# A change to a kernel

A Trainium2 kernel in raw Bass. Each change is traced through the code before it is run; then its result is given, and at the end why.

## The inputs

From the reference program:

~~~python
kernel_name = 'mk_perceiver_d1_seqx_r2_ca53b5'
~~~

The reference program's inputs, by name, type and shape:

~~~text
x: float32 [8, 64, 512]
ctx_1024: float32 [8, 1601, 512]
mask_BxS2_ik0: int32 [8, 1601]
L0_xattn_q_w: float32 [512, 512]
L0_xattn_q_b: float32 [512]
L0_xattn_k_w: float32 [512, 512]
L0_xattn_k_b: float32 [512]
L0_xattn_v_w: float32 [512, 512]
L0_xattn_v_b: float32 [512]
L0_attn_W_q: float32 [512, 512]
L0_ffn_gate_w: float32 [512, 8]
L0_ffn_gate_b: float32 [8]
L0_ffn_w1: float32 [8, 512, 2048]
L0_ffn_b1: float32 [8, 2048]
L0_ffn_w2: float32 [8, 2048, 512]
L0_ffn_b2: float32 [8, 512]
~~~

## The kernel

This version passes the check below. Parts that the changes do not touch are left out, as marked.

~~~python
from contextlib import ExitStack
import concourse.bass as bass
from concourse import mybir
ALU = mybir.AluOpType
ACT = mybir.ActivationFunctionType
AX = mybir.AxisListType
F32 = mybir.dt.float32
F32R = mybir.dt.float32r
BF16 = mybir.dt.bfloat16
I32 = mybir.dt.int32
U32 = mybir.dt.uint32
P = 128
BANK = 512
B, S, D = 8, 64, 512
LASTB = B - 1
T = B * S
TT = T // P
C = D // P
# ... lines 19 to 22 left out
KP = KT * P
KC = 400
NKC = 4
LKP = LK + LK % 2
CC = KP // NKC
# ... lines 28 to 30 left out
FC = 4
# ... lines 32 to 70 left out
MINE = slice(0, EARLY * P)
# ... lines 72 to 76 left out
FIRST_K = 2 * NKC
FIRST_C, REST_C = slice(0, C // 2), slice(C // 2, C)
# ... lines 79 to 96 left out
def count(b, last, step):
    return NW * b + FIRST_K + ITEMS[last].index(step) + 1
def keys(k):
    return slice(KC * k, KC * (k + 1) if k < NKC - 1 else LKP)
def wide(bank, k):
    return bank[:, 0:keys(k).stop - KC * k]
# ... lines 103 to 111 left out
def before_bank(b, last, step):
# ... lines 113 to 116 left out
    return NW * b + FIRST_K + max(ITEMS[0].index(RING[0][other]) + 1 - NW, q - 3)
def pt_before(j):
    last = j - PTD if j >= PTD else max(m for m in range(NPT) if m % PTD == j) - NPT
    return last + 1 + PTD
def layer(nc, x, ctxT, mask, qwT, kwT, vwT, wqT, bias3, v_b, gate_w, gate_b, w1, b1, w2, b2, out):
    with ExitStack() as top:
        def sem(name):
            return top.enter_context(nc.semaphore(name))
        def sb(stack, name, shape, dt):
            return stack.enter_context(nc.sbuf_tensor(name, shape, dt))
        x_rows = nc.dram_tensor("x_rows", (E * CAP, D), F32).ap()
        y_rows = nc.dram_tensor("y_rows", (LASTE * SLOTS, D), F32).ap()
        x_by_expert = x_rows.rearrange("(e s) d -> e s d", e=E)
        y_by_expert = y_rows.rearrange("(e s) d -> e s d", e=LASTE)
        work = [top.enter_context(nc.psum_tensor(f"work{i}", [P, BANK], F32)) for i in range(4)]
        ptp = [top.enter_context(nc.psum_tensor(f"ptp{i}", [P, BANK], F32)) for i in range(3)]
        pv = top.enter_context(nc.psum_tensor("pv", [P, BANK], F32))
        ident = sb(top, "ident", [P, P], F32)
        ones = sb(top, "ones", [P, P], F32)
        qT = sb(top, "qT", [P, C, T], F32)
        biasT = sb(top, "biasT", [P, 3 * C], F32)
        stat = sb(top, "stat", [P, 64], F32)
        rsum = sb(top, "rsum", [P, B, 8], F32)
        rtok = sb(top, "rtok", [P, TT, 16], F32)
        xs = sb(top, "xs", [P, TT, D], F32)
        hn = sb(top, "hn", [P, TT, D], F32)
        with ExitStack() as m:
            kw = [sb(m, f"kw_{n}", [P, C, D], F32R) for n in ("hi", "lo")]
            vw = [sb(m, f"vw_{n}", [P, C, D], F32R) for n in ("hi", "lo")]
            cx = [sb(m, f"cx_{n}", [P, C, KP], F32R) for n in ("hi", "lo")]
            kk = [sb(m, f"kk_{n}", [P, 2, LKP], F32R) for n in ("hi", "lo")]
            pr = sb(m, "pr", [P, 4, KP], F32)
            negmask = sb(m, "negmask", [P, LKP], BF16)
            raw = sb(m, "raw", [P, 2, C, CC], F32)
            qbd = [sb(m, f"qbd_{n}", [P, 2, P], F32R) for n in ("hi", "lo")]
            folded = sb(m, "folded", [P, 2 * P], F32)
            summed = sb(m, "summed", [P, 2 * P], F32)
            smx = sb(m, "smx", [P, 8, NKC], F32)
            nmx = sb(m, "nmx", [P, 8], F32)
# ... lines 156 to 163 stand in the diff
                qwraw = sb(m2, "qwraw", [P, C, D], F32)
            qw_lo = sb(m, "qw_lo", [P, C, D], F32R)
            kwraw = sb(m, "kwraw", [P, C, D // 2], F32)
            brow = sb(m, "brow", [3 * C, P], F32)
        with ExitStack() as m:
            hT = sb(m, "hT", [P, C, T], F32)
            gT = sb(m, "gT", [P, C, T], F32)
            gw = sb(m, "gw", [P, C, E], F32)
            gb = sb(m, "gb", [P, TT, E], F32)
            b1r = sb(m, "b1r", [P, P], F32)
            b2raw = sb(m, "b2raw", [BK, D], F32)
            b2s = sb(m, "b2s", [BK, D], F32R)
            w1raw = sb(m, "w1raw", [P, 2, C, 512], F32)
            w2raw = sb(m, "w2raw", [P, 2, FC, D], F32)
            with ExitStack() as m2:
                y_out_rows = sb(m2, "y_out_rows", [P, ST, D], F32)
                y_low_rows = sb(m2, "y_low_rows", [P, D], F32)
            ys = [sb(m, f"y_{n}", [P, ST, D], F32R) for n in ("hi", "lo")]
# ... lines 182 to 190 left out
            before = sb(m, "before", [P, P], BF16)
# ... lines 192 to 202 left out
            xrow = sb(m, "xrow", [P, ST, D], F32)
# ... lines 204 to 215 left out
            with ExitStack() as m2:
                got_rows = sb(m2, "got_rows", [P, 2, TT, D], F32)
            xn = [sb(m, f"xn_{n}", [P, TT, D], F32R) for n in ("hi", "lo")]
            w1s = [sb(m, f"w1_{n}", [P, 2, C, 512], F32R) for n in ("hi", "lo")]
            hf = sb(m, "hf", [P, FC, SLOTS], F32)
            w2s = [sb(m, f"w2_{n}", [P, 2, FC, D], F32R) for n in ("hi", "lo")]
            with ExitStack() as m2:
                pre = sb(m2, "pre", [P, TT, P], F32)
# ... lines 224 to 227 left out
        wq2 = raw[:].rearrange("p a c n -> p (a c n)")[:, 0:C * D].rearrange("p (c n) -> p c n", c=C)
        vb = hn[:, TT - 1]
        qw = [qw_hi, qw_lo]
        vwraw = pr[:, 1:3, 0:D * C // 2].rearrange("p a (b n) -> p a b n", n=D)
        ld_x, ld_b = sem("x_loaded"), sem("biases_loaded")
        ld_qw, ld_vw = sem("q_weight_loaded"), sem("v_weight_loaded")
# ... lines 234 to 239 left out
        consts = sem("constants_ready")
# ... lines 241 to 244 left out
        t_full = sem("pre_psum_full")
        t_out = sem("pre_psum_drained")
        q_hi, q_lo = sem("q_weight_hi"), sem("q_weight_lo")
        xt_lo = sem("x_turned_lo")
        w_hi, w_lo = sem("weight_hi"), sem("weight_lo")
        c_hi, c_lo = sem("context_hi"), sem("context_lo")
# ... lines 251 to 253 left out
        kv_hi = sem("keys_values_hi")
        w_free = sem("work_bank_drained")
# ... lines 256 to 264 left out
        ld2 = [sem(f"late_load{i}") for i in range(6)]
# ... lines 266 to 292 left out
        yb = ptp + [pv]
        turn_banks = [work[1], work[2], yb[2], work[3]]
        def sum_bank(last, g):
            return work[3] if last and g == 3 else pv
        def scattered(ph, e):
            return 0 if ph == 0 else 1 + E * (ph - 1) + e
        last_banks = [yb[2], yb[3], work[0], work[1]]
# ... lines 300 to 311 left out
        def _(sp):
            def load_chunk(b, k, first=False):
                if not first:
                    own(sp, c_lo, NKC * b + k - 1)
                src = ctxT[b:b + 1] if isinstance(b, int) else ctxT[bass.ds(b, 1)]
                sp.dma_start(raw[:, k % 2], src[:, :, k * CC:(k + 1) * CC].rearrange(
                    "o (c p) n -> p (o c) n", p=P)).then_inc(ld_raw[k % 2], 16)
            def load_mask(b):
                src = mask[b:b + 1, :] if isinstance(b, int) else mask[bass.ds(b, 1), :]
                sp.dma_start(pr[:, 0, 0:LK].bitcast(I32), src.broadcast_to([P, LK])).then_inc(ld_mask, 16)
            sp.dma_start(brow[:], bias3).then_inc(ld_b, 16)
            def load_kw(h):
                cols = slice(h * D // 2, (h + 1) * D // 2)
                sp.wait_ge(kw0_lo, 1)
                sp.wait_ge(w_lo, 1)
                sp.dma_start(kwraw[:], kwT[:, cols].rearrange("(c p) n -> p c n", p=P)).then_inc(ld_kw[h], 16)
            for cs, kw_sem, c_sem in ((FIRST_C, ld_kw0, ld_c0), (REST_C, ld_kw[0], ld_raw[0])):
                rows = slice(cs.start * P, cs.stop * P)
                sp.dma_start(kwraw[:, cs], kwT[rows, 0:D // 2].rearrange("(c p) n -> p c n", p=P)
                             ).then_inc(kw_sem, 16)
# ... lines 332 to 338 stand in the diff
            for a in range(2):
                sp.dma_start(vwraw[:, a], vwT[a * D // 2:(a + 1) * D // 2, :].rearrange("(b p) n -> p b n", p=P)
# ... lines 341 to 347 stand in the diff
                sp.dma_start(x_by_expert[e, T:CAP], x[0:CAP - T]).then_inc(x_init, 16)
            for b in range(LASTB):
                for k in range(NKC):
                    load_chunk(b + 1, k)
                first_rows(b)
                own(sp, pt_full, NPT * b + 3 * TPH)
                load_mask(b + 1)
            first_rows(LASTE)
            sp.wait_ge(c_lo, NKC * B)
            sp.dma_start(wq2, wqT.rearrange("(c p) n -> p c n", p=P)).then_inc(ld2[1], 16)
            sp.wait_ge(w_free, count(LASTB, 1, ("v", 1, TPH - 1)))
            sp.dma_start(b1r[:], b1.rearrange("e (k j) -> (e k) j", j=P)).then_inc(ld2[4], 16)
            sp.dma_start(gw[:], gate_w.rearrange("(c p) n -> p c n", p=P)).then_inc(ld2[2], 16)
            sp.dma_start(gb[:], gate_b.broadcast_to([P, TT * E])).then_inc(ld2[3], 16)
            for i in range(BK // E):
                sp.dma_start(b2raw[i * E:(i + 1) * E, :], b2).then_inc(ld2[5], 16)
            def load_w1(ph, e, p, first=False):
                s, n = p % 2, e + E * ph
                if not first:
                    own(sp, w1_lo, NP * n + p - 1)
                src = w1[e:e + 1] if isinstance(e, int) else w1[bass.ds(e, 1)]
                sp.dma_start(w1raw[:, s], src[:, :, p * 512:(p + 1) * 512].rearrange(
                    "o (c p) n -> p (o c) n", p=P)).then_inc(ld_w1[s], 16)
            def load_w2(ph, e, p, first=False):
                s, n = p % 2, e + E * ph
                if not first:
                    own(sp, w2_lo, NP * n + p - 1)
                src = w2[e:e + 1] if isinstance(e, int) else w2[bass.ds(e, 1)]
                sp.dma_start(w2raw[:, s], src[:, p * 512:(p + 1) * 512, :].rearrange(
                    "o (c p) n -> p (o c) n", p=P)).then_inc(ld_w2[s], 16)
            def load_x(ph, e):
                n = e + E * ph
                own(sp, xg_full, 2 * n)
                src = x_by_expert[e:e + 1] if isinstance(e, int) else x_by_expert[bass.ds(e, 1)]
                low, mid, high = ph * SLOTS, ph * SLOTS + P, (ph + 1) * SLOTS
                sp.dma_start(xrow[:, 0], src[:, low:mid, :].rearrange("o p d -> p (o d)")).then_inc(ld_xr, 16)
                sp.dma_start(xrow[0:TAIL, 1], src[:, mid:high, :].rearrange("o p d -> p (o d)")).then_inc(ld_xr, 16)
            def expert(ph, e, fresh=False, last=False):
                for p in range(NP):
# ... lines 387 to 391 left out
                    if p == 1 and not last:
                        if fresh:
                            sp.wait_ge(x_sent, 16 * 2 * TT)
# ... lines 395 to 404 left out
            def crowded_experts(ph):
                experts(ph)
                if ph == BLOCKS - 1:
                    sp.wait_ge(y_out, TT * (scattered(ph, LASTE) + 2))
            overflow(sp, crowded_experts)
            for t in range(TT):
                sp.wait_ge(y_out, TT + t + 1)
                sp.dma_start(out[t * P:(t + 1) * P, :], xs[:, t]).then_inc(stored, 16)
            sp.wait_ge(stored, 16 * TT)
        @block.gpsimd
        def _(pool):
            pool.memset(ident[:], 0.0).then_inc(consts, 1)
            pool.memset(ones[:], 1.0).then_inc(consts, 1)
            pool.wait_ge(consts, 2)
            pool.affine_select(out=ident[:], in_=ident[:], compare_op=ALU.not_equal, fill=1.0, base=0,
                               pattern=[[-1, P]], channel_multiplier=1).then_inc(consts, 1)
            for q in qbd:
                pool.memset(q[:].bitcast(F32), 0.0).then_inc(consts, 1)
            pool.memset(pr[:, :, LKP:KP], 0.0).then_inc(consts, 1)
            pool.wait_ge(consts, 6)
            def ctx_lo(b, k):
                own(pool, c_hi, NKC * b + k + 1)
# ... lines 427 to 440 stand in the diff
            pool.sem_inc(att_over, 1)
            pool.wait_ge(att_over, 4)
            pool.memset(pre[:], 0.0).then_inc(zeroed, 1)
            pool.iota(iota_e[:], pattern=[[0, TT], [1, E]], base=0, channel_multiplier=0,
                      allow_small_or_imprecise_dtypes=True).then_inc(zeroed, 1)
            pool.iota(iota_s[:], pattern=[[1, SLOTS]], base=1, channel_multiplier=0,
                      allow_small_or_imprecise_dtypes=True).then_inc(zeroed, 1)
            pool.iota(slot_id[:], pattern=[[SLOTS, BLOCKS], [P, ST]], base=1, channel_multiplier=1,
                      allow_small_or_imprecise_dtypes=True).then_inc(zeroed, 1)
            pool.wait_ge(zeroed, 4)
            pool.tensor_scalar(slot_id[TAIL:P, :, 1], slot_id[TAIL:P, :, 1], -float(TAIL), None,
                               ALU.add).then_inc(zeroed, 1)
# ... lines 453 to 460 left out
            for t in range(EARLY):
                pool.wait_ge(x_hi, t + 1)
                pool.tensor_tensor(xn[1][:, t], hn[:, t], xn[0][:, t].bitcast(F32), ALU.subtract).then_inc(x_lo, 1)
            pool.wait_ge(rows_done, 1)
            pool.wait_ge(x_init, 16 * 2 * E)
            for k in range(2):
                for t in range(TT):
                    pool.indirect_dma_start(x_rows, bass.IndirectOffsetOnAxis(ap=row_i[:, k, t:t + 1], axis=0),
                                            hn[:, t], None).then_inc(x_sent, 16)
# ... lines 470 to 482 left out
        def _(act):
            def copy(dst, src, signal):
                act.activation(dst, src, ACT.Copy).then_inc(signal, 1)
            def ctx_hi(b, k):
                act.wait_ge(ld_raw[k % 2], 16 * (2 * b + k // 2 + 1))
                copy(cx[0][:, :, k * CC:(k + 1) * CC], raw[:, k % 2], c_hi)
            def root(o, ts):
                act.wait_ge(var_done, o)
                act.activation(stat[:, 44 + ts[0]:45 + ts[-1]], stat[:, 40 + ts[0]:41 + ts[-1]],
                               ACT.Sqrt).then_inc(root_done, 1)
            def key_hi(h, j, bank):
                k, m = j // 2, j % 2
                act.activation(kk[0][:, m, keys(k)], wide(work[bank], k), ACT.Identity,
                               bias=biasT[:, C + 2 * h + m:C + 2 * h + m + 1]).then_inc(kv_hi, 1)
            def kv_item(b, last, step):
# ... lines 498 to 502 left out
                else:
                    n = min(2, KT - 2 * j)
                    src = by_pair((ptp if spare(step) else work)[bank], n)
                    dst = value_parts(vv, j, n)[0]
                    act.activation(dst[0], src[0], ACT.Copy)
                    copy(dst[1], src[1], kv_hi)
            def first_keys(js):
                for j in js:
                    act.wait_ge(w_full, j + 1)
                    key_hi(0, j, j % 4)
            act.wait_ge(consts, 2)
            act.activation(stat[:, 60:61], ones[:, 0:1], ACT.Sqrt)
            act.wait_ge(t_full, 1)
            copy(biasT[:], pv[:, 0:3 * C], t_out)
            first = slice(0, D // 2)
            act.wait_ge(ld_kw0, 16)
            copy(kw[0][:, FIRST_C, first], kwraw[:, FIRST_C], kw0_hi)
            act.wait_ge(ld_c0, 16)
            copy(cx[0][:, FIRST_C, 0:CC], raw[:, 0, FIRST_C], c0_hi)
            act.wait_ge(ld_kw[0], 16)
            copy(kw[0][:, REST_C, first], kwraw[:, REST_C], w_hi)
            act.wait_ge(ld_raw[0], 16)
            copy(cx[0][:, REST_C, 0:CC], raw[:, 0, REST_C], c_hi)
            ctx_hi(0, 1)
            act.wait_ge(t_out, 1)
# ... lines 528 to 546 stand in the diff
                act.wait_ge(t_full, C + 2 + c)
                act.activation(qT[:, c], yb[c][:], ACT.Identity, bias=biasT[:, c:c + 1]).then_inc(q_done, 1)
                if c == 1:
                    act.wait_ge(ld_kw[1], 16)
                    copy(kw[0][:, :, D // 2:D], kwraw[:], w_hi)
            def exponentials(b, r):
                act.wait_ge(nmx_done, 8 * b + r + 1)
                row = pr[:, r % 4, 0:LKP]
                total = rsum[:, b, r:r + 1] if isinstance(b, int) else rsum[:, bass.ds(b, 1), r]
                act.activation(row, row, ACT.Exp, bias=nmx[:, r:r + 1], accum_out=total).then_inc(exp_done, 1)
            def pt_item(b, j):
# ... lines 558 to 560 left out
                copy(pt[:, j % PTD, 0:n, :, 0, :],
# ... lines 562 to 569 left out
            LAST_READ = {(CC * (k + 1) - 1) // (2 * P): k for k in range(NKC)}
            def body(b, last=False):
                for step in STEPS[last]:
# ... lines 573 to 575 left out
                    if kind == "v" and a == 1 and j in LAST_READ and not last:
                        ctx_hi(b + 1, LAST_READ[j])
# ... lines 578 to 590 left out
            act.activation(stat[:, 60:61], ones[:, 0:1], ACT.Sqrt)
            def w1_part(ph, e, p, fresh=False):
# ... lines 593 to 596 left out
                copy(w1s[0][:, s], w1raw[:, s], w1_hi)
            def w2_part(ph, e, p, fresh=False):
# ... lines 599 to 602 left out
                copy(w2s[0][:, s], w2raw[:, s], w2_hi)
            def turned(k, t, bank):
                act.wait_ge(m_full, filled(f"turn{k}_{t}"))
                copy(hT[:, :, t * P:(t + 1) * P], bank[:].rearrange("p (c n) -> p c n", c=C), m_out)
            def early_query(m_):
                act.wait_ge(m_full, filled(f"q0_{m_}"))
                copy(gT[:, m_, MINE], work[m_ - 1][:, MINE], m_out)
            def tokens_hi(t):
                act.wait_ge(ln2, TT + t + 1)
                copy(xn[0][:, t], hn[:, t], x_hi)
# ... lines 613 to 616 left out
            copy(b1T[:], pv[:, 0:P], m_out)
# ... lines 618 to 625 left out
            copy(gT[:, :, EARLY * P:T], work[3][:].rearrange("p (c n) -> p c n", c=C), m_out)
# ... lines 627 to 635 left out
            def gathered(n):
                for i in range(2):
                    act.wait_ge(xg_full, 2 * n + i + 1)
                    copy(xg[:, 2 * i:2 * i + 2, 0], yb[2 + i][:, 0:2 * SLOTS].rearrange("p (c n) -> p c n", c=2), xg_hi)
            def outputs(ph, e):
# ... lines 641 to 646 left out
                for i in range(ST):
                    copy(ys[0][:, i], yb[i][:], y_hi)
# ... lines 649 to 654 left out
            def expert(ph, e, fresh=False, first=False, last=False):
                n = e + E * ph
                def low_part(p, f):
# ... lines 658 to 661 left out
                    col = 16 * e + FC * p + f
                    bias = b1T[:, col:col + 1] if isinstance(e, int) else b1T[:, bass.ds(col, 1)]
                    act.activation(hf[:, f], work[f][:, SLOTS:2 * SLOTS], ACT.Identity, bias=bias).then_inc(h_part, 1)
# ... lines 665 to 699 left out
            act.wait_ge(ld2[5], 16 * (BK // E))
            copy(b2s[:], b2raw[:], b2_hi)
# ... lines 702 to 704 left out
        def _(pe):
# ... lines 706 to 716 left out
            pe.wait_ge(consts, 3)
            pe.wait_ge(ld_b, 16)
            pe.transpose(pv[:, 0:3 * C], brow[:], ident[0:3 * C, 0:3 * C]).then_inc(t_full, 1)
            def key_item(b, h, j, bank):
                k, m = j // 2, j % 2
                if m == 0:
                    pe.wait_ge(c_lo, NKC * b + k + 1)
                products(wide(bank, k), lambda i, c: kw[i][:, c, (2 * h + m) * P:(2 * h + m + 1) * P],
                         lambda i, c: cx[i][:, c, keys(k)]).then_inc(w_full, 1)
            def value_item(h, j, bank):
                for n in range(min(2, KT - 2 * j)):
                    kt = 2 * j + n
                    last = products(bank[:, n * 2 * P:(n + 1) * 2 * P],
                                    lambda i, c: cx[i][:, c, kt * P:(kt + 1) * P],
                                    lambda i, c: vw[i][:, c, h * 2 * P:(h + 1) * 2 * P])
                last.then_inc(w_full, 1)
            def score_pair(b, last, a, k):
# ... lines 734 to 736 left out
                pe.wait_ge(w_free, before_bank(b, last, both[1]))
                for i, j in PASSES:
                    for rt in range(2):
                        rows = slice(2 * HD * rt, 2 * HD * (rt + 1))
                        ins = pe.matmul(wide(work[bank_of(last, both[rt])], k), qbd[i][rows, cc, :],
                                        kk[j][rows, cc, keys(k)], start=(i, j) == (0, 0), stop=(i, j) == (1, 0))
                        if (i, j) == (1, 0):
                            ins.then_inc(w_full, 1)
            def turn_rows_of(t, bank):
                for c in range(C):
                    last = pe.transpose(bank[:, c * P:(c + 1) * P], qT[:, c, t * P:(t + 1) * P], ident[:])
                return last
            def turn_tile(t, bank):
                for c in range(C):
                    last = pe.transpose(bank[:, c * P:(c + 1) * P], hn[:, t, c * P:(c + 1) * P], ident[:])
# ... lines 752 to 754 left out
            def item(b, last, step):
                kind, a, k = step
                bank = (ptp if spare(step) else work)[bank_of(last, step)]
# ... lines 758 to 761 left out
                if not spare(step):
                    pe.wait_ge(w_free, before_bank(b, last, step))
                elif k >= PTD:
                    pe.wait_ge(w_free, count(b, last, ("v", a, k - PTD)))
                if kind == "k":
                    key_item(b + 1 if a == 0 else b, a, k, bank)
# ... lines 768 to 775 left out
                elif kind == "q":
                    if k == 0:
                        pe.wait_ge(ld2[1], 16)
                        pe.wait_ge(w_free, count(b, last, ("n", 0, EARLY - 1)))
                    early_query(k, bank).then_inc(w_full, 1)
            READY = {(0, 0): ((kw0_hi, w_hi), (c0_hi, c_hi)), (0, 1): ((c0_lo, c_lo),), (1, 0): ((kw0_lo, w_lo),)}
            for i, j in PASSES:
                for half, cs in enumerate((FIRST_C, REST_C)):
                    for ready in READY[i, j]:
                        pe.wait_ge(ready[half], 1)
                    for m in range(2):
                        for c in range(cs.start, cs.stop):
                            first, final = c == 0 and (i, j) == PASSES[0], c == C - 1 and (i, j) == PASSES[-1]
                            last = pe.matmul(work[m][:, 0:KC], kw[i][:, c, m * P:(m + 1) * P], cx[j][:, c, 0:KC],
                                             start=first, stop=final)
                            if final:
# ... lines 792 to 804 stand in the diff
            pe.wait_ge(q_lo, 1)
            for m_ in range(C):
                products(yb[m_][:], lambda i, c: qw[i][:, c, m_ * P:(m_ + 1) * P],
                         lambda i, c: xnT[i][:, c]).then_inc(t_full, 1)
            pe.wait_ge(w_lo, 3)
            pe.sem_inc(pt_used, PTD)
            def turn(b, last, j):
                g, first = j // TPH, 2 * (j % TPH)
                pe.wait_ge(pt_lo, NPT * b + pt_before(j))
                if j % (2 * TPH) == 0:
                    pe.wait_ge(w_free, count(b, last, ("v", g // 2, TPH - 1)))
                if j % TPH == 0:
                    pe.wait_ge(exp_done, 8 * b + 2 * g + 2)
                for n in range(min(2, KT - first)):
                    for rt in range(2):
                        ins = pe.transpose(ptp[j % PTD][:, (2 * n + rt) * P:(2 * n + rt + 1) * P],
                                            pr[:, (2 * g + rt) % 4, (first + n) * P:(first + n + 1) * P], ident[:])
                ins.then_inc(pt_full, 1)
            def weigh(b, last, j):
# ... lines 824 to 828 left out
                elif first == 0:
                    pe.wait_ge(w_free, count(b, last, ITEMS[last][-1]))
# ... lines 831 to 860 left out
            def self_values(t, bank):
                pe.wait_ge(pre_done, 2 * (t + 1))
                pe.matmul(bank[:], pre[:, t], hn[:, t], start=True, stop=True).then_inc(m_full, 1)
            def logits(t):
                pe.wait_ge(m_out, copied(f"turn1_{t}"))
                bank = work[0] if t < EARLY else yb[1]
                return plain(bank[:, t * E:(t + 1) * E], lambda c: hT[:, c, t * P:(t + 1) * P], lambda c: gw[:, c])
            pe.wait_ge(w_free, count(LASTB, 1, ITEMS[1][-1]))
            early_query(1, work[0]).then_inc(m_full, 1)
# ... lines 870 to 872 left out
            pe.wait_ge(ld2[4], 16)
            pe.wait_ge(pv_free, 4 * B)
            pe.transpose(pv[:, 0:P], b1r[:], ident[:]).then_inc(m_full, 1)
            for m_ in range(2, C):
                early_query(m_, work[m_ - 1]).then_inc(m_full, 1)
# ... lines 878 to 880 left out
            for t in range(EARLY):
                self_scores(t, work[t])
# ... lines 883 to 886 left out
            for m_ in range(C):
                last = plain(work[3][:, m_ * P:(m_ + 1) * P], lambda c: wq2[:, c, m_ * P:(m_ + 1) * P],
# ... lines 889 to 896 left out
            pe.wait_ge(ld2[2], 16)
# ... lines 898 to 903 left out
            def earlier_tokens(ts, bank):
                for t in ts:
# ... lines 906 to 970 left out
            def hidden(n, p, fresh=False):
# ... lines 972 to 975 left out
                for f in range(FC):
                    if not fresh:
                        pe.wait_ge(h_sum, FC * (NP * n + p) + f - 3)
                    for c in range(C):
                        pe.matmul(work[f][:, 0:2 * SLOTS], w1s[0][:, s, c, f * P:(f + 1) * P],
                                  xg[:, c].rearrange("p i n -> p (i n)"), start=c == 0, stop=False)
                        last = pe.matmul(work[f][:, 0:SLOTS], w1s[1][:, s, c, f * P:(f + 1) * P], xg[:, c, 0],
# ... lines 983 to 1003 left out
            def biases(ts):
                pe.wait_ge(cwT_done, 1)
                pe.wait_ge(b2_lo, 1)
                for t in ts:
# ... lines 1008 to 1010 left out
            def turn_rows():
                for t in range(TT):
                    last = pe.transpose(yb[2][0:E, t * P:(t + 1) * P], place[:, t, 0:E], ident[:])
                last.then_inc(m_full, 1)
                pe.wait_ge(cw_done, 3)
                for t in range(TT):
                    last = pe.transpose(yb[3][0:BK, t * P:(t + 1) * P], cw_k[:, t], ident[:])
# ... lines 1018 to 1059 left out
        def _(dve):
            steps = [0]
            def step(ins):
                ins.then_inc(chain, 1)
                steps[0] += 1
            def join():
                dve.wait_ge(chain, steps[0])
            st = stat[:, 0:24].rearrange("p (t s) -> p t s", t=TT)
            mv = stat[:, 24:32].rearrange("p (t s) -> p t s", t=TT)
            def statistics(src, ts):
# ... lines 1070 to 1081 stand in the diff
                            lambda: dve.tensor_tensor(z, z, v, ALU.mult),
                            lambda: dve.tensor_scalar(z, z, -0.5, 1.5, ALU.mult, ALU.add),
                            lambda: dve.tensor_tensor(y, y, z, ALU.mult)):
                    step(ins())
                    join()
            def normed(src, dst, signal, t):
                dve.tensor_scalar(dst[:, t], src[:, t], mv[:, t, 0:1], stat[:, 32 + t:33 + t],
                                  ALU.subtract, ALU.mult).then_inc(signal, 1)
            def layer_norm(src, dst, signal, o, ts=range(TT)):
                norm_weights(o, ts)
                for t in ts:
                    normed(src, dst, signal, t)
            def convert_mask(b):
# ... lines 1095 to 1100 stand in the diff
            step(dve.memset(negmask[:, LK:LKP], LOWEST))
            first = slice(0, D // 2)
            for cs, kw_ready, kw_done, c_ready, c_done in ((FIRST_C, kw0_hi, kw0_lo, c0_hi, c0_lo),
                                                           (REST_C, w_hi, w_lo, c_hi, c_lo)):
                dve.wait_ge(kw_ready, 1)
                dve.tensor_tensor(kw[1][:, cs, first], kwraw[:, cs], kw[0][:, cs, first].bitcast(F32),
                                  ALU.subtract).then_inc(kw_done, 1)
# ... lines 1108 to 1128 stand in the diff
                    cols = slice((a % 2) * S, (a % 2 + 1) * S)
                    tok = slice(b * S, (b + 1) * S) if isinstance(b, int) else bass.ds(b * S, S)
                    return qT[rows, 2 * h:2 * h + 2, tok], [q[rows, :, cols] for q in qbd]
                for a in range(HPC):
                    src, (hi, lo) = parts(a)
                    dve.tensor_copy(hi, src).then_inc(qbd_done, 1)
                own(dve, qbd_done, (2 * b + h) * 2 * HPC + HPC)
                for a in range(HPC):
                    src, (hi, lo) = parts(a)
                    dve.tensor_tensor(lo, src, hi.bitcast(F32), ALU.subtract).then_inc(qbd_done, 1)
            def row_weights(ts):
                bs = slice(2 * ts.start, 2 * ts.stop)
                dve.wait_ge(exp_done, 8 * bs.stop)
                for a in range(2):
                    for odd in range(2):
                        step(dve.tensor_copy(rtok[odd * S:(odd + 1) * S, ts.start:ts.stop, a:16:2],
                                             rsum[a * S:(a + 1) * S, bs.start + odd:bs.stop:2, :]))
                join()
                step(dve.reciprocal(rtok[:, ts.start:ts.stop], rtok[:, ts.start:ts.stop]))
                join()
            def scaled(t, bank):
                return dve.tensor_tensor(hn[:, t].rearrange("p (h d) -> p h d", d=HD),
                                         bank[:].rearrange("p (h d) -> p h d", d=HD),
                                         rtok[:, t].rearrange("p (h o) -> p h o", o=1).broadcast_to([P, 16, HD]), ALU.mult)
            def residual(t):
                step(dve.tensor_tensor(xs[:, t], xs[:, t], hn[:, t], ALU.add))
                join()
                statistics(xs, [t])
            def item(b, last, step):
                kind, a, k = step
                bank = (ptp if spare(step) else work)[bank_of(last, step)]
                if kind in "kv":
                    dve.wait_ge(kv_hi, NKV * b + FIRST_K + KV[last].index(step) + 1)
                if kind == "k":
                    key_lo(a, k, bank_of(last, step))
                elif kind == "v":
# ... lines 1165 to 1167 left out
                    dve.tensor_tensor(lo[0], src[0], hi[0].bitcast(F32), ALU.subtract)
                    dve.tensor_tensor(lo[1], src[1], hi[1].bitcast(F32), ALU.subtract).then_inc(w_free, 1)
                elif kind == "a":
                    dve.wait_ge(w_full, count(b, last, step))
                    scaled(k, bank).then_inc(w_free, 1)
                elif kind == "n":
                    dve.wait_ge(w_full, count(b, last, step))
                    dve.tensor_copy(hT[:, :, k * P:(k + 1) * P], bank[:].rearrange("p (c n) -> p c n", c=C)
                                    ).then_inc(w_free, 1)
                elif kind == "q":
                    dve.wait_ge(w_full, count(b, last, step))
                    dve.tensor_copy(gT[:, k, MINE], bank[:, MINE]).then_inc(w_free, 1)
                elif kind == "s":
                    own(dve, w_full, count(b, last, step))
                    sl = keys(k)
                    dve.tensor_tensor_reduce(pr[:, a % 4, sl], wide(bank, k), negmask[:, sl], SCALE, LOWEST,
                                             ALU.add, ALU.max, smx[:, a, k:k + 1]).then_inc(w_free, 1)
                    if k == NKC - 1:
                        dve.wait_ge(w_free, count(b, last, step))
# ... lines 1187 to 1191 left out
            def pt_item(b, j):
                dve.wait_ge(pt_hi, NPT * b + j + 1)
                n = min(2, KT - 2 * (j % TPH))
                dve.tensor_tensor(pt[:, j % PTD, 0:n, :, 1, :],
                                  ptp[j % PTD][:, 0:n * 2 * P].rearrange("p (n r d) -> p n r d", n=n, r=2),
                                  pt[:, j % PTD, 0:n, :, 0, :].bitcast(F32), ALU.subtract).then_inc(pt_lo, 1)
            def group_out(b, last, g):
                own(dve, folded_done, 4 * b + g + 1)
                sums = sum_bank(last, g)
                for rt in range(2):
                    rows = slice(2 * HD * rt, 2 * HD * (rt + 1))
                    ins = dve.tensor_tensor(summed[rows], sums[rows, rt * 2 * P:(rt + 1) * 2 * P], folded[rows], ALU.add)
                ins.then_inc(pv_free, 1)
                dve.wait_ge(pv_free, 4 * b + g + 2)
                for a in range(HPC):
                    rows, cols = slice(HD * a, HD * (a + 1)), slice(S * (a % 2), S * (a % 2 + 1))
                    low = slice(P + S * (a % 2), P + S * (a % 2 + 1))
                    tok = slice(b * S, (b + 1) * S) if isinstance(b, int) else bass.ds(b * S, S)
                    ins = dve.tensor_tensor(qT[rows, g, tok], summed[rows, cols], summed[rows, low], ALU.add)
                ins.then_inc(att_rows, 1)
            def body(b, last=False):
                for step in STEPS[last]:
# ... lines 1214 to 1223 left out
                    if kind == "r":
                        dve.wait_ge(w_free, count(b, last, ("a", 0, j)))
                        dve.wait_ge(vb_done, TT)
                        residual(j)
                    if kind == "l":
                        norm_weights(2, range(EARLY))
                    if kind == "m":
                        normed(xs, hn, ln2, j)
                    if kind == "q":
                        row_weights(range(EARLY, TT))
                    if kind in "vskanq":
                        item(b, last, step)
                    if step == ("s", 3, NKC - 1):
                        query_blocks(b, 1)
                    if step == ("s", 7, NKC - 1) and not last:
# ... lines 1239 to 1256 stand in the diff
            convert_mask(0)
            dve.wait_ge(q_done, C)
            dve.sem_inc(pt_lo, PTD)
            dve.sem_inc(pv_free, 1)
            dve.wait_ge(mask_done, 1)
            for b in range(LASTB):
                body(b)
                dve.wait_ge(mask_done, b + 2)
# ... lines 1265 to 1270 left out
            layer_norm(xs, hn, ln2, 3, range(EARLY, TT))
            def w1_part(n, p):
                s = p % 2
                dve.wait_ge(w1_hi, NP * n + p + 1)
                dve.tensor_tensor(w1s[1][:, s], w1raw[:, s], w1s[0][:, s].bitcast(F32),
                                  ALU.subtract).then_inc(w1_lo, 1)
            def w2_part(n, p):
                s = p % 2
                dve.wait_ge(w2_hi, NP * n + p + 1)
                dve.tensor_tensor(w2s[1][:, s], w2raw[:, s], w2s[0][:, s].bitcast(F32),
                                  ALU.subtract).then_inc(w2_lo, 1)
            def add(t, bank):
                dve.wait_ge(m_full, filled(f"own{t}"))
                step(dve.tensor_tensor(xs[:, t], xs[:, t], bank[:], ALU.add))
                join()
                statistics(xs, [t])
            def blocks(t, bank):
                dve.wait_ge(m_full, filled(f"pre{t}"))
                for a in range(2):
                    r = slice(S * a, S * (a + 1))
# ... lines 1291 to 1293 left out
            for t in range(EARLY):
                blocks(t, work[t])
            add(0, yb[0])
            add(1, yb[3])
            add(2, yb[2])
            layer_norm(xs, hn, ln2, 4, range(EARLY))
            blocks(EARLY, yb[1])
            add(EARLY, yb[1])
            layer_norm(xs, hn, ln2, 5, range(EARLY, TT))
            def choose(ts, bank, name):
                r = slice(ts[0], ts[-1] + 1)
                dve.wait_ge(m_full, filled(name))
                step(dve.tensor_tensor(logit[:, r], bank[:, ts[0] * E:(ts[-1] + 1) * E].rearrange("p (t e) -> p t e", e=E),
                                       gb[:, r], ALU.add))
                join()
                for t in ts:
                    step(dve.max(top8[:, t], logit[:, t]))
                join()
                for t in ts:
# ... lines 1313 to 1316 left out
                for k in range(2):
                    step(dve.tensor_tensor(best[:, k, r], iota_e[:, r], idxf[:, r, k:k + 1].broadcast_to([P, len(ts), E]),
                                           ALU.is_equal))
                join()
                dve.tensor_tensor(chosen[:, r], best[:, 0, r], best[:, 1, r], ALU.add).then_inc(chosen_done, 1)
            def picks(ts, bank, name, done):
                r = slice(ts[0], ts[-1] + 1)
                dve.wait_ge(m_full, filled(name))
                dve.wait_ge(chosen_done, done)
                dve.scalar_tensor_tensor(out=place[:, r, 0:E],
                                         in0=bank[:, ts[0] * E:(ts[-1] + 1) * E].rearrange("p (t e) -> p t e", e=E),
                                         scalar=1.0, in1=chosen[:, r], op0=ALU.add, op1=ALU.mult).then_inc(place_done, 1)
                dve.wait_ge(place_done, done)
                for t in ts:
                    dve.tensor_scalar(pick[:, t], iota_s[:], place[:, t, 0:1], None, ALU.is_equal).then_inc(pick_done, 1)
            dve.wait_ge(ld2[3], 16)
            choose(range(EARLY), work[0], "logits0")
            dve.wait_ge(x_hi, TT)
            dve.tensor_tensor(xn[1][:, EARLY], hn[:, EARLY], xn[0][:, EARLY].bitcast(F32), ALU.subtract).then_inc(last_x_lo, 1)
            picks(range(EARLY), work[1], "earlier0", 1)
            choose(range(EARLY, TT), yb[1], "logits1")
            dve.tensor_tensor(wts[:, 0], top8[:, :, 1], top8[:, :, 0], ALU.subtract).then_inc(gate_diff, 1)
            picks(range(EARLY, TT), work[2], "earlier1", 2)
            dve.tensor_copy(ones_e[:], ones[0:E, :]).then_inc(placeT_done, 1)
            def gathered(n):
                for i in range(2):
                    dve.wait_ge(xg_hi, 2 * n + i + 1)
                    dve.tensor_tensor(xg[:, 2 * i:2 * i + 2, 1], yb[2 + i][:, 0:2 * SLOTS].rearrange("p (c n) -> p c n", c=2),
                                      xg[:, 2 * i:2 * i + 2, 0].bitcast(F32), ALU.subtract).then_inc(xg_lo, 1)
            def row(e):
                mine = ident[0:E, e:e + 1] if isinstance(e, int) else ident[0:E, bass.ds(e, 1)]
# ... lines 1348 to 1353 left out
            def output_rows(e):
                dve.wait_ge(y_low, e + 1)
                dve.tensor_tensor(y_out_rows[0:TAIL, 1], yb[1][0:TAIL, :], y_low_rows[0:TAIL], ALU.add).then_inc(y_sum, 1)
            def add_rows():
                dve.wait_ge(wk_done, 1)
                dve.wait_ge(got, 16 * 2 * TT)
                for k in range(2):
                    for t in range(TT):
                        step(dve.scalar_tensor_tensor(out=xs[:, t], in0=got_rows[:, k, t], scalar=wk[:, k, t:t + 1],
                                                      in1=xs[:, t], op0=ALU.mult, op1=ALU.add))
                    join()
            def outputs(o):
                for i in range(ST):
                    dve.wait_ge(y_hi, ST * o + i + 1)
                    dve.tensor_tensor(ys[1][:, i], yb[i][:], ys[0][:, i].bitcast(F32), ALU.subtract).then_inc(y_lo, 1)
            def add_outputs(o, e):
                dve.wait_ge(y_out, TT * (o + 1))
                for t in range(TT):
                    dve.wait_ge(y_put, TT * o + t + 1)
                    col = cw[:, t, e:e + 1] if isinstance(e, int) else cw[:, t, bass.ds(e, 1)]
                    src = last_banks[t] if isinstance(o, int) and o == 0 else yb[2 + t % 2]
                    dve.scalar_tensor_tensor(out=xs[:, t], in0=src[:], scalar=col, in1=xs[:, t],
                                             op0=ALU.mult, op1=ALU.add).then_inc(y_out, 1)
            def biases(ts):
                for t in ts:
                    dve.wait_ge(m_full, filled(f"b2_{t}"))
                    dve.tensor_tensor(xs[:, t], xs[:, t], yb[2 + t % 2][:], ALU.add).then_inc(y_out, 1)
            def places_and_weights():
# ... lines 1382 to 1386 left out
                dve.tensor_tensor(b2s[B_HI2], b2raw[B_HI2], b2s[B_HI2].bitcast(F32), ALU.subtract).then_inc(b2_lo, 1)
# ... lines 1388 to 1401 left out
            def expert(ph, e, fresh=False, first=False, last=False):
                n = e + E * ph
                def summed_up(p, f):
                    dve.wait_ge(h_part, FC * (NP * n + p) + f + 1)
                    dve.tensor_tensor(hf[:, f], work[f][:, 0:SLOTS], hf[:, f], ALU.add).then_inc(h_sum, 1)
# ... lines 1407 to 1491 left out
            dve.tensor_tensor(cw_k[:, :, B_LO], cw[:], cw_hi[:].bitcast(F32), ALU.subtract).then_inc(cw_done, 1)
# ... lines 1493 to 1520 left out
~~~

## The check

Each version is built for the chip and then run in the instruction-level simulator with its race detector on. The run must end, and the outputs must be finite and agree with the reference within bounds. A version can fail by a data race, a semaphore race, a deadlock, NaN or inf, wrong values, a read of memory that it has not written, or a refusal by the build. The simulator fills memory that was never written with NaN and refuses most reads of bytes that still belong to an earlier tile.

## Change 1, to the kernel above

~~~diff
--- before.py
+++ after.py
@@ -156,8 +156,6 @@
             with ExitStack() as m2:
                 vv = sb(m2, "vv", [P, KT, 2, 2, 2, 2 * HD], F32R)
                 pt = sb(m2, "pt", [P, PTD, 2, 2, 2, P], F32R)
-            with ExitStack() as m2:
-                xin = sb(m2, "xin", [P, TT, D], F32)
             qw_hi = sb(m, "qw_hi", [P, C, D], F32R)
             xnT = [sb(m, f"xnT_{n}", [P, C, T], F32R) for n in ("hi", "lo")]
             with ExitStack() as m2:
@@ -332,7 +330,7 @@
                 sp.dma_start(raw[:, 0, cs], ctxT[0:1, rows, 0:CC].rearrange("o (c p) n -> p (o c) n", p=P)
                              ).then_inc(c_sem, 16)
             load_chunk(0, 1, True)
-            sp.dma_start(xin[:], x.rearrange("(t p) d -> p t d", p=P)).then_inc(ld_x, 16)
+            sp.dma_start(xs[:], x.rearrange("(t p) d -> p t d", p=P)).then_inc(ld_x, 16)
             load_chunk(0, 2)
             load_chunk(0, 3)
             sp.dma_start(qwraw[:], qwT.rearrange("(c p) n -> p c n", p=P)).then_inc(ld_qw, 16)
@@ -341,7 +339,7 @@
                              ).then_inc(ld_vw, 16)
             load_kw(1)
             load_mask(0)
-            sp.dma_start(xs[:], x.rearrange("(t p) d -> p t d", p=P)).then_inc(ld2[0], 16)
+            sp.wait_ge(t_full, C + 1)
             sp.dma_start(vb, v_b.broadcast_to([P, D])).then_inc(ld2[0], 16)
             def first_rows(e):
                 sp.dma_start(x_by_expert[e, 0:T], x).then_inc(x_init, 16)
@@ -427,14 +425,13 @@
                 sl = slice(k * CC, (k + 1) * CC)
                 pool.tensor_tensor(cx[1][:, :, sl], raw[:, k % 2], cx[0][:, :, sl].bitcast(F32),
                                    ALU.subtract).then_inc(c_lo, 1)
-            pool.wait_ge(c_lo, 2)
-            for k in range(2, NKC):
-                ctx_lo(0, k)
+            pool.wait_ge(c_lo, NKC)
             for b in range(1, B):
                 for k in range(NKC):
                     ctx_lo(b, k)
                 if b == B // 2:
-                    pool.wait_ge(ld2[0], 32)
+                    pool.wait_ge(ld2[0], 16)
+                    pool.wait_ge(ld_x, 16)
                     for t in range(TT):
                         pool.tensor_tensor(xs[:, t], xs[:, t], vb, ALU.add).then_inc(vb_done, 1)
             pool.wait_ge(c_lo, NKC * B)
@@ -528,19 +525,19 @@
             first_keys(range(0, 2))
             ctx_hi(0, 2)
             root(1, range(TT))
+            first_keys(range(2, 4))
+            ctx_hi(0, 3)
             act.wait_ge(ln_scale, 1)
             for t in range(TT):
-                act.activation(xin[:, t], xin[:, t], ACT.Identity, bias=stat[:, 52 + t:53 + t],
+                act.activation(hn[:, t], xs[:, t], ACT.Identity, bias=stat[:, 52 + t:53 + t],
                                scale=stat[:, 32 + t:33 + t]).then_inc(ln1, 1)
-            first_keys(range(2, 3))
-            ctx_hi(0, 3)
-            first_keys(range(3, 4))
+            first_keys(range(4, 6))
+            act.wait_ge(ld_qw, 16)
+            copy(qw_hi[:], qwraw[:], q_hi)
             for c in range(C):
                 act.wait_ge(t_full, c + 2)
                 copy(xnT[0][:, c], yb[c][:], t_out)
-            act.wait_ge(ld_qw, 16)
-            copy(qw_hi[:], qwraw[:], q_hi)
-            first_keys(range(4, FIRST_K))
+            first_keys(range(6, FIRST_K))
             act.wait_ge(ld_vw, 32)
             copy(vw[0][:].rearrange("p (a b) n -> p a b n", a=2), vwraw, w_hi)
             for c in range(C):
@@ -792,13 +789,16 @@
                                 last.then_inc(w_full, 1)
             for j in range(2, 4):
                 key_item(0, 0, j, work[j])
+            for j in range(4, 6):
+                pe.wait_ge(w_free, j - 3)
+                key_item(0, 0, j, work[j % 4])
             pe.wait_ge(ln1, TT)
             pe.wait_ge(t_out, 1)
             for c in range(C):
                 for t in range(TT):
-                    last = pe.transpose(yb[c][:, t * P:(t + 1) * P], xin[:, t, c * P:(c + 1) * P], ident[:])
+                    last = pe.transpose(yb[c][:, t * P:(t + 1) * P], hn[:, t, c * P:(c + 1) * P], ident[:])
                 last.then_inc(t_full, 1)
-            for j in range(4, FIRST_K):
+            for j in range(6, FIRST_K):
                 pe.wait_ge(w_free, j - 3)
                 key_item(0, 0, j, work[j % 4])
             pe.wait_ge(xt_lo, C)
@@ -1070,12 +1070,16 @@
                 for t in ts:
                     step(dve.bn_stats(st[:, t], src[:, t]))
                 join()
-            def norm_weights(o, ts):
+            def norm_weights(o, ts, meanwhile=()):
                 for t in ts:
                     step(dve.bn_aggr(mv[:, t], st[:, t]))
                 join()
                 v, root, y, z = (stat[:, c + ts[0]:c + 1 + ts[-1]] for c in (40, 44, 32, 48))
                 dve.tensor_scalar(v, mv[:, ts[0]:ts[-1] + 1, 1], EPS, None, ALU.add).then_inc(var_done, 1)
+                for j in meanwhile:
+                    first_key(j)
+                if meanwhile:
+                    first_ctx_lo(2)
                 dve.wait_ge(root_done, o)
                 for ins in (lambda: dve.reciprocal(y, root),
                             lambda: dve.tensor_tensor(z, y, y, ALU.mult),
@@ -1095,6 +1099,13 @@
                 dve.wait_ge(ld_mask, 16 * (b + 1))
                 dve.tensor_scalar(negmask[:, 0:LK], pr[:, 0, 0:LK].bitcast(I32), 0.0, LOWEST,
                                   ALU.is_gt, ALU.mult).then_inc(mask_done, 1)
+            def key_lo(h, j, bank):
+                k, m = j // 2, j % 2
+                sl = keys(k)
+                col = C + 2 * h + m
+                dve.scalar_tensor_tensor(out=kk[1][:, m, sl], in0=wide(work[bank], k),
+                                         scalar=biasT[:, col:col + 1], in1=kk[0][:, m, sl].bitcast(F32),
+                                         op0=ALU.add, op1=ALU.subtract).then_inc(w_free, 1)
             def weight_lo(i, w, whole):
                 dve.wait_ge(w_hi, i)
                 dve.tensor_tensor(w[1], whole, w[0].bitcast(F32), ALU.subtract).then_inc(w_lo, 1)
@@ -1108,21 +1119,20 @@
                 dve.wait_ge(c_ready, 1)
                 dve.tensor_tensor(cx[1][:, cs, 0:CC], raw[:, 0, cs], cx[0][:, cs, 0:CC].bitcast(F32),
                                   ALU.subtract).then_inc(c_done, 1)
-            dve.wait_ge(c_hi, 2)
-            dve.tensor_tensor(cx[1][:, :, CC:2 * CC], raw[:, 1], cx[0][:, :, CC:2 * CC].bitcast(F32),
-                              ALU.subtract).then_inc(c_lo, 1)
+            def first_ctx_lo(k):
+                dve.wait_ge(c_hi, k + 1)
+                sl = slice(k * CC, (k + 1) * CC)
+                dve.tensor_tensor(cx[1][:, :, sl], raw[:, k % 2], cx[0][:, :, sl].bitcast(F32),
+                                  ALU.subtract).then_inc(c_lo, 1)
+            def first_key(j):
+                dve.wait_ge(kv_hi, j + 1)
+                key_lo(0, j, j % 4)
+            first_ctx_lo(1)
             dve.wait_ge(ld_x, 16)
-            statistics(xin, range(TT))
-            norm_weights(1, range(TT))
+            statistics(xs, range(TT))
+            norm_weights(1, range(TT), (0, 1))
             dve.scalar_tensor_tensor(out=stat[:, 52:52 + TT], in0=mv[:, :, 0], scalar=-1.0, in1=stat[:, 32:32 + TT],
                                      op0=ALU.mult, op1=ALU.mult).then_inc(ln_scale, 1)
-            def key_lo(h, j, bank):
-                k, m = j // 2, j % 2
-                sl = keys(k)
-                col = C + 2 * h + m
-                dve.scalar_tensor_tensor(out=kk[1][:, m, sl], in0=wide(work[bank], k),
-                                         scalar=biasT[:, col:col + 1], in1=kk[0][:, m, sl].bitcast(F32),
-                                         op0=ALU.add, op1=ALU.subtract).then_inc(w_free, 1)
             def query_blocks(b, h):
                 def parts(a):
                     rows = slice(HD * a, HD * (a + 1))
@@ -1239,18 +1249,20 @@
                         query_blocks(b + 1, 0)
                 if not last:
                     convert_mask(b + 1)
-            for j in range(FIRST_K):
-                if j == 4:
-                    for c in range(C):
-                        dve.wait_ge(t_out, c + 2)
-                        dve.tensor_tensor(xnT[1][:, c], yb[c][:], xnT[0][:, c].bitcast(F32), ALU.subtract).then_inc(xt_lo, 1)
-                if j == 6:
-                    dve.wait_ge(q_hi, 1)
-                    dve.tensor_tensor(qw_lo[:], qwraw[:], qw_hi[:].bitcast(F32), ALU.subtract).then_inc(q_lo, 1)
-                dve.wait_ge(kv_hi, j + 1)
-                key_lo(0, j, j % 4)
+            for j in range(2, 4):
+                first_key(j)
+            first_ctx_lo(3)
+            for j in range(4, 6):
+                first_key(j)
+            dve.wait_ge(q_hi, 1)
+            dve.tensor_tensor(qw_lo[:], qwraw[:], qw_hi[:].bitcast(F32), ALU.subtract).then_inc(q_lo, 1)
+            for c in range(C):
+                dve.wait_ge(t_out, c + 2)
+                dve.tensor_tensor(xnT[1][:, c], yb[c][:], xnT[0][:, c].bitcast(F32), ALU.subtract).then_inc(xt_lo, 1)
+            for j in range(6, FIRST_K):
+                first_key(j)
             weight_lo(2, [w[:].rearrange("p (a b) n -> p a b n", a=2) for w in vw], vwraw)
-            dve.wait_ge(consts, 5)
+            dve.wait_ge(consts, 6)
             dve.wait_ge(q_done, 2)
             query_blocks(0, 0)
             weight_lo(3, [w[:, :, D // 2:D] for w in kw], kwraw[:])
~~~

### Trace

1. Hunks in order.
   - The SBUF tensor `xin` is removed. It stood on the `vv` base, where `qw_hi` also stands.
   - SP loads x into `xs` under `ld_x`. The second `xs` load is gone, and `vb` (`hn[:, 3]`) is loaded after `t_full >= C + 1`.
   - Pool waits for `c_lo >= NKC`, loses chunks 2 and 3 of batch 0, and waits for `ld2[0] >= 16` and `ld_x >= 16`.
   - ACT normalises `xs` into `hn`. Keys 2 and 3 and chunk 3 come earlier; keys 4 and 5 and `qw_hi` precede the `xnT` copies.
   - PE computes keys 4 and 5 before the transposes, which now read `hn`.
   - DVE `norm_weights` gains `meanwhile`: keys 0 and 1 and chunk 2.
   - `key_lo` moves up; `first_ctx_lo` and `first_key` are new.
   - The DVE prologue is reordered, and the `consts` wait goes from 5 to 6.

2. Removal of `xin`. Its scope closed before `qw_hi` was allocated, so later addresses do not move. `xin` and `qw_hi` shared bytes: T = 512 gives TT = 4 and C = 4, 8 KiB per partition each. Could the earlier `copy(qw_hi[:], qwraw[:], q_hi)` destroy LN data that PE still needs? PE now reads `hn[:, t, ...]`, a top-level tensor, so nothing live sits under `qw_hi`. `qw_lo` overlays `qwraw` byte for byte and is written by one same-pattern subtract after `q_hi`, as before. No new allocation exists.

3. Who writes `xs` and `hn` before the first read? `xs` is filled by the DMA with `ld_x`. DVE waits `ld_x, 16` before `statistics(xs, ...)`. ACT reads `xs` after `ln_scale`, which DVE raises after that wait. All four `hn` tiles are written with `ln1`, and PE waits `ln1, TT`. The F32 transpose operands keep their type and shape. The bias and scale columns 52..55 and 32..35 are complete before `ln_scale`: the last scale step is joined, and the bias op carries the increment itself.

4. Can the `vb` DMA overwrite `hn[:, 3]` too soon? `t_full` becomes 1 with the bias transpose and 2..5 with c = 0..3. SP waits for 5, which is the last transpose of c = 3. The Trainium skill's tensor engine page says matmuls complete in program order, so every `hn` read is over, and the ACT write precedes it through `ln1`. The q products raise `t_full` only beyond 5. The hazard closes at `sp.wait_ge(t_full, C + 1)`.

5. Pool then updates `xs` in place at b = 4. Does any first-layer reader remain? The chain is DVE stats joined, then `ln_scale`, ACT `ln1`, PE `t_full`, SP's DMA, `ld2[0]` = 16, Pool. One DMA increments `ld2[0]` on printed lines, so 16 is the full count and replaces 32. `ld_x` covers the x data. A second waiter on `ld2[0]` in the omitted lines cannot be seen.

6. Chunk counts. DVE raises `c_lo` to 1 (REST_C), 2 (`first_ctx_lo(1)`), 3 (inside `norm_weights`) and 4 (`first_ctx_lo(3)`). SP `load_chunk(0,2)` needs 1, `(0,3)` needs 2, `(1,0)` needs 3 and `(1,1)` needs 4. Each is the count at which the raw half has been read: `raw[0]` holds chunk 2 until 3, `raw[1]` chunk 3 until 4. ACT's read precedes through `c_hi`. Pool waits for 4 before its own first increment to 5, so the two incrementing engines never overlap. Pool's first write of `cx[1]` also follows `own(pool, c_hi, 5)`, which ACT raises only in `body`. No semaphore race appears.

7. Deadlock walk, first part.
   - ACT produces `c_hi` 1 and 2, then waits `w_full` 1 and 2. PE needs only the first halves and `c_lo` 1, which DVE gives before any LN work. `kv_hi` becomes 2.
   - `ctx_hi(0,2)` needs `ld_raw[0]` = 32, loaded after `c_lo` 1. `c_hi` becomes 3.
   - `root(1)` waits `var_done` 1. DVE before it waits only `c_hi` 2 and `ld_x`.
   - DVE then waits `kv_hi` 1 and 2 and `c_hi` 3, all issued by ACT before `root`, so it reaches `root_done` 1. `w_free` is 2 and `c_lo` is 3.

8. Middle part. ACT takes keys 2 and 3: PE needs `c_lo` 2. Then `ctx_hi(0,3)` needs `ld_raw[1]` = 32, issued after `c_lo` 2; `c_hi` is 4. ACT waits `ln_scale`, which DVE reaches without more input. ACT writes `hn` and waits `w_full` 5 and 6. PE keys 4 and 5 need `w_free` 1 and 2 and `c_lo` 3; all exist from step 7. DVE takes keys 2 and 3 (`w_free` 4), chunk 3 (`c_lo` 4), then keys 4 and 5 once `kv_hi` is 6.

9. Last part. PE waits `ln1` 4 and `t_out` 1 and transposes; ACT needs `ld_qw`, which SP issued before its new wait. ACT raises `q_hi`, then `t_out` 2..5. DVE waits `q_hi`, then `t_out` 2..5, the order in which ACT raises them. PE keys 6 and 7 need `w_free` 3 and 4 and `c_lo` 4. ACT reaches them after `t_out` 5, DVE after `xt_lo`. PE's `xt_lo` and `q_lo` waits follow. SP's new wait blocks only `vb` and batch-1 loads, none of which the prologue needs. `load_kw(1)` and both vw loads stand ahead of it. No cycle.

10. PSUM. Key 4 overwrites `work[0]` after `w_free` 1, which follows `kv_hi` 1, so both readers are finished. Key 5 is likewise with 2; keys 6 and 7 use banks 2 and 3 after 3 and 4. `pv` is transposed into only after `t_out` 1, which ends the bias read. The q products reuse `yb` after `xt_lo` 4, which covers ACT's reads through `t_out`. No two engines share a bank unordered.

11. The inserted DVE work inside `norm_weights`: it reads `work`, `biasT`, `kk[0]`, and writes `kk[1]`. `biasT` is ordered by `kv_hi`. The Vector page warns that same-engine read-after-write is unsafe without a wait; `v` is read later only after `root_done`, which depends on its `var_done`. `mv` was joined. `key_lo`, `first_key` and `first_ctx_lo` are all bound before the first call with a nonempty `meanwhile`; later callers pass none.

12. Pool's early `c_lo` increments once carried the order of the `pr[:, :, LKP:KP]` memset to PE. Is it lost? Constants count ident, ones, select, two `qbd`, and `pr`: six. DVE now waits 6 before `query_blocks`. PE's reads of that pad in `turn` come after `exp_done`, which depends on DVE's `nmx` work. That closes the pad. Both `qbd` memsets are covered too.

13. Weighing. No printed path gives a fault. The riskiest new access is the `vb` DMA into `hn[:, 3]` after it served as LN output; `sp.wait_ge(t_full, C + 1)` closes it, with the pad order closed by `dve.wait_ge(consts, 6)`. Residual risk lies in omitted uses of `ld2[0]`. The forecast is a pass.

Verdict before the run: it passes the check (chance of passing: 90 in 100).

### Result

The version passed the check. It also gave the right result on a Trainium2 chip.

## Why change 1 passed

A near version failed with a data race:

~~~text
RaceCondition: Single-core race (core 0)
WRITE(qw_hi) without proper synchronization with prior op READ(xin) which is PE instruction #74, but this WRITE is only synchronized with PE instructions through #73.
Prior Instruction I-4177 :  PE Matmult wait:S[pre_psum_drained]>=1 out=[dt.float32@ptp0_set:[[512, 128], [1, 128]]] in=[dt.float32@ident_set:[[128, 128], [1, 128]], dt.float32@xin_set:[[2048, 128], [1, 128]]] start_tensor_calc=True stop_tensor_calc=True is_transpose=True tile_size=(128, 128) tile_position=(0, 0) 
[cut]
~~~

From that version to this one (the hunks that bear on the fault; 4 others are left out):

~~~diff
--- before.py
+++ after.py
@@ -157,6 +157,4 @@
                 vv = sb(m2, "vv", [P, KT, 2, 2, 2, 2 * HD], F32R)
                 pt = sb(m2, "pt", [P, PTD, 2, 2, 2, P], F32R)
-            with ExitStack() as m2:
-                xin = sb(m2, "xin", [P, TT, D], F32)
             qw_hi = sb(m, "qw_hi", [P, C, D], F32R)
             xnT = [sb(m, f"xnT_{n}", [P, C, T], F32R) for n in ("hi", "lo")]
@@ -342,5 +340,5 @@
             load_kw(1)
             load_mask(0)
-            sp.dma_start(xs[:], x.rearrange("(t p) d -> p t d", p=P)).then_inc(ld2[0], 16)
+            sp.wait_ge(t_full, C + 1)
             sp.dma_start(vb, v_b.broadcast_to([P, D])).then_inc(ld2[0], 16)
             def first_rows(e):
@@ -531,5 +530,5 @@
             act.wait_ge(ln_scale, 1)
             for t in range(TT):
-                act.activation(xin[:, t], xin[:, t], ACT.Identity, bias=stat[:, 52 + t:53 + t],
+                act.activation(hn[:, t], xs[:, t], ACT.Identity, bias=stat[:, 52 + t:53 + t],
                                scale=stat[:, 32 + t:33 + t]).then_inc(ln1, 1)
             first_keys(range(4, 6))
@@ -798,5 +797,5 @@
             for c in range(C):
                 for t in range(TT):
-                    last = pe.transpose(yb[c][:, t * P:(t + 1) * P], xin[:, t, c * P:(c + 1) * P], ident[:])
+                    last = pe.transpose(yb[c][:, t * P:(t + 1) * P], hn[:, t, c * P:(c + 1) * P], ident[:])
                 last.then_inc(t_full, 1)
             for j in range(6, FIRST_K):
~~~

The weak place is moving `copy(qw_hi[:], qwraw[:], q_hi)` ahead of ACT's `act.wait_ge(t_full, c + 2)` loop. The old kernel kept LN output in `xin`, whose closed scope left its bytes to `qw_hi`; that loop finished at `t_full` 5, after all sixteen transposes, before ACT wrote `qw_hi`.

The near version made the move but kept `xin`. Its message names the pair: WRITE(qw_hi) against READ(xin) by PE #74, with ordering only through #73. Before the copy, ACT's last PE wait is in `first_keys(range(4, 6))`, `w_full` 6, the end of key 5. #74 is likely the first transpose: its output is `ptp0` and its wait is `pre_psum_drained` >= 1.

Here ACT writes `hn[:, t]` and PE reads `hn`, a top-level tensor, so `qw_hi` overlays nothing live. The rule, from message and code: a write into reused bytes must be ordered after the last reader on another engine.

The move brings a new reuse: `vb` is `hn[:, TT - 1]`. `sp.wait_ge(t_full, C + 1)` waits for 5, the last transpose; the skill's TensorE page says matmuls complete in program order. Dropping that wait is not run. Change 1 also raises the `consts` wait from 5 to 6; no run shown isolates it.

The trace in hindsight. The forecast was right. Step 2 decided it, and step 4 closed the new reuse.
Step 7, "PE needs only the first halves and `c_lo` 1": `READY` also makes PE wait for `w_hi`, `c_hi` and `w_lo` at 1.
Step 7, "waits only `c_hi` 2 and `ld_x`": DVE also waits `kw0_hi`, `c0_hi`, `w_hi`, `c_hi` 1 and its own `chain`. ACT raises the cross-engine ones earlier.
Step 9, "blocks only `vb` and batch-1 loads": every later SP instruction waits too, `first_rows(0)` included.
Step 11, "it reads `work`, `biasT`, `kk[0]`, and writes `kk[1]`": the inserted `first_ctx_lo(2)` also reads `raw[:, 0]` and `cx[0]` and writes `cx[1]`, after `c_hi` 3.
Step 12 rests partly on left-out `nmx_done` lines, step 6 on the unprinted `own`. The pass settles for the simulator, and the correct chip result supports, the doubt over left-out `ld2[0]` uses.

To carry over. When a copy into a buffer is moved earlier, find every tensor whose closed scope shares its bytes and that is used before the copy, and check that the waits still ahead of the copy cover that tensor's last reader before it. If the data moves to another buffer instead, check the next writer of that one.
